# A change to a kernel

A Trainium2 kernel in raw Bass for eight cores. Each change is traced through the code before it is run; then its result is given, and at the end why.

## The inputs

From the reference program:

~~~python
kernel_name = 'mk_seq_preln_d1_jaxref_1024_0ae864'
def setup_inputs(seed: int = 0):
    np.random.seed(seed)
    _w = jnp.asarray
    def _L0_attn_setup():
        import jax, jax.numpy as jnp
        import numpy as np
        D_MODEL = 1024
        SCALE = float(np.sqrt(D_MODEL))
        key = jax.random.key(seed)
        k1, k2, k3 = jax.random.split(key, 3)
        input_data = jax.random.normal(k1, (4, 2048, D_MODEL), dtype=jnp.float32)
        qk = jax.random.normal(k2, (D_MODEL, D_MODEL), dtype=jnp.float32) / SCALE
        ov = jax.random.normal(k3, (D_MODEL, D_MODEL), dtype=jnp.float32) / SCALE
        return {'input_data': input_data, 'qk': qk, 'ov': ov}
    _L0_attn_in = _L0_attn_setup()
    def _L0_ffn_setup():
        import jax, jax.numpy as jnp
        import numpy as np
        from jax import lax
        DIM = 1024
        N_EXPERTS = 16
        TOPK = 4
        N_GROUPS = 4
        TOPK_GROUPS = 2
        ROUTE_SCALE = 1.0
        INTER = 512
        SHARED_INTER = 2 * INTER
        def _gate(x, gate_w):
            T = x.shape[0]
            logits = x @ gate_w.T
            scores = jax.nn.softmax(logits.astype(jnp.float32), axis=-1)
            original_scores = scores
            g = scores.reshape(T, N_GROUPS, N_EXPERTS // N_GROUPS)
            group_scores = g.max(axis=-1)
            _, gidx = lax.top_k(group_scores, TOPK_GROUPS)
            gmask = jnp.zeros_like(group_scores).at[jnp.arange(T)[:, None], gidx].set(1.0)
            masked = (g * gmask[..., None]).reshape(T, N_EXPERTS)
            _, indices = lax.top_k(masked, TOPK)
            weights = jnp.take_along_axis(original_scores, indices, axis=1)
            weights = weights * ROUTE_SCALE
            return (weights.astype(x.dtype), indices)
        key = jax.random.key(seed)
        ks = jax.random.split(key, 8)
        s = lambda fan_in: 1.0 / np.sqrt(fan_in)
        return {'x': jax.random.normal(ks[0], (2, 1024, DIM), dtype=jnp.float32), 'gate_w': jax.random.normal(ks[1], (N_EXPERTS, DIM), dtype=jnp.float32) * s(DIM), 'w1': jax.random.normal(ks[2], (N_EXPERTS, DIM, INTER), dtype=jnp.float32) * s(DIM), 'w2': jax.random.normal(ks[3], (N_EXPERTS, INTER, DIM), dtype=jnp.float32) * s(INTER), 'w3': jax.random.normal(ks[4], (N_EXPERTS, DIM, INTER), dtype=jnp.float32) * s(DIM), 'ws1': jax.random.normal(ks[5], (DIM, SHARED_INTER), dtype=jnp.float32) * s(DIM), 'ws2': jax.random.normal(ks[6], (SHARED_INTER, DIM), dtype=jnp.float32) * s(SHARED_INTER), 'ws3': jax.random.normal(ks[7], (DIM, SHARED_INTER), dtype=jnp.float32) * s(DIM)}
    _L0_ffn_in = _L0_ffn_setup()
    _d = {
        "L0_attn_input_data": _L0_attn_in["input_data"],
        "L0_attn_qk": _L0_attn_in["qk"],
        "L0_attn_ov": _L0_attn_in["ov"],
        "L0_ffn_gate_w": _L0_ffn_in["gate_w"],
        "L0_ffn_w1": _L0_ffn_in["w1"],
        "L0_ffn_w2": _L0_ffn_in["w2"],
        "L0_ffn_w3": _L0_ffn_in["w3"],
        "L0_ffn_ws1": _L0_ffn_in["ws1"],
        "L0_ffn_ws2": _L0_ffn_in["ws2"],
        "L0_ffn_ws3": _L0_ffn_in["ws3"],
    }
    _x0 = _d["L0_attn_input_data"]
    _d["L0_attn_input_data"] = jax.random.normal(jax.random.fold_in(jax.random.key(seed), 1), (2, 8192, 1024), dtype=_x0.dtype)
    del _x0
    return _d
~~~

## The kernel

This version passes the check below. Parts that the changes do not touch are left out, as marked.

~~~python
import contextlib
import numpy as np
import concourse.bass as bass
import concourse.mybir as mybir
from concourse.bass_utils import run_bass_kernel_spmd
F32 = mybir.dt.float32
BF16 = mybir.dt.bfloat16
I32 = mybir.dt.int32
U32 = mybir.dt.uint32
AF = mybir.ActivationFunctionType
ALU = mybir.AluOpType
AX = mybir.AxisListType
D = 1024
SEQ = 8192
NSLOT = 16
NT = NSLOT * 128
NPANEL = 8
PKT = 8
# ... lines 19 to 24 left out
NTH = NT // TCH
GT = 16 * NSLOT
TOPK = 4
NTILE = (TOPK * NT + NEXP * 127) // 128
NROW = NTILE * 128
NW = NEXP * 128
WCOL = 12288
# ... lines 32 to 38 stand in the diff
    return STREAM[i % NSTR] + i // NSTR
TAB = {}
# ... lines 41 to 45 left out
JOBS = []
for _p in range(NPANEL):
    for _m in range(2 * _p, NSLOT):
        JOBS.append((_p, _m))
FIRST = [next(j for j, (p, m) in enumerate(JOBS) if p == q) for q in range(NPANEL)] + [len(JOBS)]
NUNIT = NSLOT + NPANEL * PKT
NQ = 32
NCONV = NEXP * WCOL // CVW
UNITS = [("own", k) for k in range(4)]
for _k in range(4):
    UNITS += [("own", 4 + _k), ("key", 2 * _k), ("key", 2 * _k + 1)]
NFRONT = len(UNITS)
UNITS += [("own", _k) for _k in range(8, NSLOT)] + [("key", _k) for _k in range(PKT, NPANEL * PKT)]
# ... lines 59 to 64 left out
TURNS = [n for n in range(NUNIT) if ON_PE[n]]
TURN_DMA = [n for n in range(NUNIT) if not ON_PE[n]]
def finish_at(m):
    return FIRST[m // 2] + m % 2 if m >= 2 else 14 + m
def attention_order():
# ... lines 70 to 93 left out
    def after(j):
        for m in range(NSLOT):
            d = j - finish_at(m)
            if d == 3:
                order.append(("fnorm", m))
            elif d == 4:
                order.append(("ftp", m))
            elif d == 5:
                order.append(("fov", m))
# ... lines 103 to 106 left out
    for j in range(len(JOBS)):
        order.append(("qk", j))
# ... lines 109 to 112 left out
        if j >= 2:
            order.append(("pv", j - 2))
        if 1 <= j < 9:
            order += [("q", 15 + 2 * j), ("qe", 15 + 2 * j)]
        while nu < NUNIT and UNIT_JOB[nu] <= j:
            order.append(("unit", nu))
# ... lines 119 to 124 left out
    j = len(JOBS)
    order += [("ll", j - 1), ("pt", j - 1), ("pv", j - 2)]
    after(j)
    order.append(("pv", j - 1))
# ... lines 129 to 141 stand in the diff
BANK = [use for use in ORDER if use[0] in ("tp", "ftp") or (use[0] == "q" and use[1] >= 16)]
BANK = [use for use in BANK if use[0] != "tp" or use[1] >= NFRONT]
STGB = [n % 5 if n < NFRONT else n % 3 for n in range(NUNIT)]
STGN = [STGB[:n + 1].count(STGB[n]) for n in range(NUNIT)]
STGP = [max([q for q in range(n) if STGB[q] == STGB[n]], default=-1) for n in range(NUNIT)]
QENG = ["A" if g < 16 or g % 2 == 0 else "V" for g in range(NQ)]
QA = [QENG[:g].count("A") for g in range(NQ + 1)]
QV = [QENG[:g].count("V") for g in range(NQ + 1)]
VBUF = [0, 1, 0, 1, 2, 0, 1, 2]
SUSERS = [(what, k) for what, k in ORDER if what in ("qk", "fov")]
SUIX = {use: i for i, use in enumerate(SUSERS)}
class Once:
# ... lines 154 to 156 left out
    def wait_ge(self, sem, value):
        if value > self.got.get(sem.name, 0):
            self.eng.wait_ge(sem, value)
            self.got[sem.name] = value
def _bcast(ap, inner):
    return bass.AP(ap.tensor, ap.offset, [list(ap.ap[0]), list(ap.ap[1]), [0, inner]])
def b3(a, inner):
    return a.rearrange("p (a b) -> p a b", b=inner)
def build_program():
    nc = bass.Bass("TRN2", target_bir_lowering=False)
    x_seq = nc.dram_tensor("x_seq", [SEQ, D], F32, kind="ExternalInput").ap()
    x_own = nc.dram_tensor("x_own", [NSLOT, 128, D], F32, kind="ExternalInput").ap()
# ... lines 169 to 180 left out
    with contextlib.ExitStack() as stk:
        def sem(name):
            return stk.enter_context(nc.semaphore(name))
# ... lines 184 to 195 left out
        STG2 = sb("STG2", [128, D], F32, attn)
        XOWNF = sb("XOWNF", [128, D], F32, attn)
        FT = sb("FT", [128, D], BF16, attn)
        MASKBB = sb("MASKBB", [128, 512], BF16, attn)
        def acc(m):
            return ACC[:, m * D:(m + 1) * D]
        def smc(c, n=1):
            return SM[:, c:c + n]
        def stg(n):
# ... lines 205 to 212 left out
        def lncell(n, k, count=1):
            at = [32, 40, 96, 104][n % 4] + k
            return SM[:, at:at + 1] if count == 1 else SM[:, at:at + 9:8]
        Q = sb("Q", [128, 8 * NT], BF16, attn)
# ... lines 217 to 225 left out
        PS_S = [ps("PS_SE", [128, 1024], F32, pan), ps("PS_SO", [128, 1024], F32, pan)]
# ... lines 227 to 232 left out
        consts_set, cv_done = sem("consts_set"), sem("cv_done")
        idb_in, mask_in, ovb_in = sem("idb_in"), sem("mask_in"), sem("ovb_in")
        qkb_in = [sem(f"qkb_in{i}") for i in range(4)]
        o_tp, o_ev = sem("o_tp"), sem("o_ev")
        s13_in, s2_in = [sem("s13_in0"), sem("s13_in1")], [sem("s2_in0"), sem("s2_in1")]
        x_ld = [sem(f"x_ld{i}") for i in range(5)]
        u_stat, u_scale, u_norm = sem("u_stat"), sem("u_scale"), sem("u_norm")
        xt_in = [sem(f"xt_in{i}") for i in range(8)]
        q_mm, q_evv, q_eva = sem("q_mm"), sem("q_evv"), sem("q_eva")
# ... lines 242 to 248 stand in the diff
        def kslice(buf, dch, lo, n):
            return KP[buf][:, dch * 1024 + lo: dch * 1024 + lo + n]
        def vslice(p, kt, lo, n):
# ... lines 252 to 257 stand in the diff
                return ROWS[:, (k % 4) * D:(k % 4 + 1) * D]
            return vslice(k // PKT, k % PKT, 0, 1024)
        def unit_cols(n):
            kind, k = UNITS[n]
            if kind == "own":
                at = ((k // 4) % 2) * 4096
                return b3(XLNT[:, at: at + 4096], 512)[:, :, (k % 4) * 128:(k % 4 + 1) * 128]
            kt = k % PKT
            return b3(KP[(k // PKT) % 2][:, :], 1024)[:, :, kt * 128:(kt + 1) * 128]
        def turn_out(n):
            return PSPT if n < NFRONT and n % 2 else PSTP
        def rows_free(w, k):
# ... lines 270 to 275 stand in the diff
        def q_taken(w, g):
# ... lines 277 to 280 left out
        def width(j):
            p, m = JOBS[j]
# ... lines 283 to 285 left out
        def last_job(m):
            return FIRST[m // 2] + m % 2
# ... lines 288 to 293 left out
        def bank_free(w, use):
# ... lines 295 to 298 left out
            elif what == "q":
# ... lines 300 to 302 left out
        def cols_free(w, n):
            kind, k = UNITS[n]
            if kind == "own":
                if k >= 8:
                    w.wait_ge(q_mm, 8 * (k // 4 - 1))
            elif k >= 2 * PKT:
                w.wait_ge(qk_done, FIRST[k // PKT - 1])
        def s_free(w, k):
            if k >= 2:
# ... lines 312 to 314 left out
                else:
                    w.wait_ge(f_add, n + 1)
        def att_sync(s):
            w = Once(s)
            def transpose(n):
                w.wait_ge(u_norm, n + 1)
# ... lines 321 to 325 left out
            for what, n in LOADS:
# ... lines 327 to 335 stand in the diff
                    src = x_own[k] if kind == "own" else x_seq[k * 128:(k + 1) * 128, :]
                    s.dma_start(stg(n), src).then_inc(x_ld[STGB[n]], 16)
        def att_gpsimd(g):
# ... lines 339 to 344 left out
            for q in range(4):
                cols = slice(q * 2048, (q + 1) * 2048)
                w.wait_ge(u_norm, 2 * q)
# ... lines 348 to 350 left out
            for what, k in ORDER:
# ... lines 352 to 354 left out
                elif what == "qk":
                    due += CONV_RATE[JOBS[k][0]] if k >= 2 else 0.0
                    while c < min(NCONV, int(due)):
                        w.wait_ge(qk_done, k + 1)
                        convert(g, c)
                        c += 1
                    if k == len(JOBS) - 4:
                        w.wait_ge(pv_done, FIRST[6])
                        g.dma_start(WS[0][:, 0:8192], w_img[NEXP][:, 0:8192]).then_inc(s13_in[0], 16)
                    elif k == len(JOBS) - 1:
                        w.wait_ge(u_norm, NUNIT)
                        g.dma_start(WS[0][:, 8192:WCOL], w_img[NEXP][:, 8192:WCOL]).then_inc(s2_in[0], 16)
                        w.wait_ge(qk_done, FIRST[7])
                        g.dma_start(WS[1][:, 0:8192], w_img[NEXP + 1][:, 0:8192]).then_inc(s13_in[1], 16)
        def convert(g, c):
            n, lo = c // 6, (c % 6) * CVW
            src = w_img[n][:, lo: lo + CVW]
            rows = slice(n * 128, (n + 1) * 128)
            dst = wb13[rows, lo: lo + CVW] if lo < 8192 else wb2[rows, lo - 8192: lo - 8192 + CVW]
            g.dma_start(dst, src).then_inc(cv_done, 16)
        def att_vector(v):
            w = Once(v)
            w.wait_ge(consts_set, 4)
            def unit(u):
                w.wait_ge(x_ld[STGB[u]], 16 * STGN[u])
                w.wait_ge(u_norm, u - 3)
                w.wait_ge(u_stat, 4 * u)
                v.bn_stats(BST[:, 0:6], stg(u)[:, 0:512]).then_inc(u_stat, 1)
                v.bn_stats(BST[:, 6:12], stg(u)[:, 512:1024]).then_inc(u_stat, 1)
                w.wait_ge(u_stat, 4 * u + 2)
                at = [32, 40, 96, 104][u % 4]
                v.bn_aggr(SM[:, at:at + 2], BST[:, :]).then_inc(u_stat, 1)
                w.wait_ge(u_stat, 4 * u + 3)
                v.tensor_scalar(lncell(u, NMEAN), lncell(u, MEAN), -1.0, None, ALU.mult).then_inc(u_stat, 1)
            def tp(n):
                w.wait_ge(o_tp, TURNS.index(n) + 1)
                cols_free(w, n)
                v.tensor_copy(unit_cols(n), b3(turn_out(n)[:, :], 128)).then_inc(o_ev, 1)
            def softmax(j):
                p, m = JOBS[j]
                par, ext = j % 2, width(j)
                S = PS_S[SUIX[("qk", j)] % 2]
                w.wait_ge(qk_done, j + 1)
                w.wait_ge(nm_done, j - 1)
                v.reduce_max(smc(C_NRM + par), S[:, 0:ext], axis=AX.X, negate=True).then_inc(mx_done, 1)
# ... lines 400 to 411 left out
            def ll(j):
                p, m = JOBS[j]
# ... lines 414 to 421 left out
            def pv(j):
                p, m = JOBS[j]
                w.wait_ge(pv_done, j + 1)
                if p == 0:
                    if m >= 10:
                        w.wait_ge(q_mm, NQ)
                    v.tensor_copy(acc(m), PS_PV[:, :]).then_inc(ac_done, 1)
                else:
                    w.wait_ge(ac_done, FIRST[p])
                    v.scalar_tensor_tensor(acc(m), acc(m), smc(C_ALPHA + j % 3), PS_PV[:, :],
                                           ALU.mult, ALU.add).then_inc(ac_done, 1)
            def fnorm(m):
                w.wait_ge(ll_done, last_job(m) + 1)
                w.wait_ge(f_norm, m - 1)
# ... lines 436 to 444 stand in the diff
                v.bn_stats(FST[:, 0:6], acc(m)[:, 0:512]).then_inc(f_bn, 1)
                v.bn_stats(FST[:, 6:12], acc(m)[:, 512:1024]).then_inc(f_bn, 1)
                w.wait_ge(f_bn, 3 * m + 2)
                v.bn_aggr(MV[:, 2 * m: 2 * m + 2], FST[:, :]).then_inc(f_bn, 1)
            for what, k in ORDER:
                if what == "unit":
                    unit(k)
                elif what == "te":
                    tp(k)
                elif what == "qe":
# ... lines 455 to 458 left out
                elif what == "qk":
                    softmax(k)
                elif what == "ll":
                    ll(k)
                elif what == "pv":
                    pv(k)
                elif what == "fnorm":
                    fnorm(k)
                elif what == "fov":
                    fov(k)
        def att_scalar(s):
            w = Once(s)
            w.wait_ge(consts_set, 4)
            def scales(u, count, before):
                w.wait_ge(u_stat, 4 * (u + count))
                s.activation(lncell(u, LNV, count), lncell(u, VAR, count), AF.Ln,
                             bias=CONST[:, 2:3]).then_inc(u_scale, 1)
                w.wait_ge(u_scale, before + 1)
                s.activation(lncell(u, RSTD, count), lncell(u, LNV, count), AF.Exp,
# ... lines 478 to 483 left out
            def norm(u):
# ... lines 485 to 489 left out
                elif k >= 4:
                    w.wait_ge(o_tp, UIX[("own", k - 4)] + 1)
                s.activation(unit_row(u), stg(u), AF.Identity, scale=lncell(u, RSTD),
                             bias=lncell(u, NMR)).then_inc(u_norm, 1)
# ... lines 494 to 505 left out
            def softmax(j):
                p, m = JOBS[j]
                par, ext = j % 2, width(j)
                S = PS_S[SUIX[("qk", j)] % 2]
# ... lines 510 to 525 left out
            def fnorm(m):
                w.wait_ge(ac_done, last_job(m) + 1)
                w.wait_ge(f_rl, m + 1)
                w.wait_ge(f_tp, m)
                w.wait_ge(u_norm, NFRONT)
                s.activation(FB[:, :], acc(m), AF.Identity, scale=smc(C_RL + m % 2)).then_inc(f_norm, 1)
            def ftp(m):
                w.wait_ge(f_tp, m + 1)
                w.wait_ge(f_mm, m)
                s.copy(FT[:, :], PSTP[:, :]).then_inc(f_tev, 1)
# ... lines 536 to 554 left out
        def att_tensor(t):
            w = Once(t)
            w.wait_ge(idb_in, 16)
            def tp(n):
                w.wait_ge(u_norm, n + 1)
# ... lines 560 to 567 left out
            def qproj(g):
# ... lines 569 to 576 left out
                for dch in range(8):
                    at = (sg % 2) * 4096 + dch * 512
# ... lines 579 to 581 left out
            def qk(j):
                p, m = JOBS[j]
                k = SUIX[("qk", j)]
                S = PS_S[k % 2]
# ... lines 586 to 599 left out
                ins.then_inc(qk_done, 1)
# ... lines 601 to 621 left out
            def ftp(m):
                w.wait_ge(f_norm, m + 1)
# ... lines 624 to 628 left out
            def fov(m):
# ... lines 630 to 639 left out
                ins.then_inc(f_mm, 1)
            for what, k in ORDER:
# ... lines 642 to 647 left out
                elif what == "pt":
                    pt(k)
                elif what == "pv":
                    pv(k)
                elif what == "ftp":
                    ftp(k)
                elif what == "fov":
# ... lines 655 to 665 left out
        XF = sb("XF", [128, 8 * NT], BF16)
# ... lines 667 to 670 left out
        XLO = sb("XLO", [128, 2048], BF16)
# ... lines 672 to 675 left out
        LOG = sb("LOG", [128, GT], F32)
        EXPS = sb("EXPS", [128, GT], F32)
        GSC = sb("GSC", [128, GT], F32)
        POSI = sb("POSI", [128, TOPK * NSLOT], I32)
# ... lines 680 to 686 stand in the diff
        WIXF, EI, TRIF = SCR[:, 0:2 * NTILE], SCR[:, 1280:1280 + NTILE], SCR[:, D + 128:D + 256]
        XRL = WB1[:, 6 * D:12 * D]
        HOTB, HOTJ, TOKV = WB1[:, 0:2048], WB1[:, 2048:2048 + 16 * NTILE], WB1[:, 3328:3328 + 32 * NTILE]
        GWF, POSF = SCR[:, D:D + 128], SCR[:, D:D + TOPK * NSLOT]
# ... lines 691 to 703 left out
        LOP = ps("LOP", [128, 1024], BF16, low)
# ... lines 705 to 715 left out
        NX = NTILE + NSH
        def tab(name):
            at, n = TAB[name]
# ... lines 719 to 723 left out
        def xfs(dch, m):
            at = (m // 4) * 4096 + dch * 512 + (m % 4) * 128
# ... lines 726 to 728 left out
        def xlo(lane):
            return XLO[:, lane * D:(lane + 1) * D]
# ... lines 731 to 738 left out
        def four(buf, m, n):
            return buf[:, (m % 4) * n:(m % 4) * n + n]
# ... lines 741 to 751 left out
        gw_in, tab_in = sem("gw_in"), sem("tab_in")
        gw_split, t_const = sem("gw_split"), sem("t_const")
        t_ln, t_norm, t_split = sem("t_ln"), sem("t_norm"), sem("t_split")
        t_hi, t_hiev, t_lo, t_loev = sem("t_hi"), sem("t_hiev"), sem("t_lo"), sem("t_loev")
        g_mm, g_log = sem("g_mm"), sem("g_log")
        r_step, r_log, r_exp, r_sel = sem("r_step"), sem("r_log"), sem("r_exp"), sem("r_sel")
        r_rank, r_pos, r_wix = sem("r_rank"), sem("r_pos"), sem("r_wix")
        xn_out, sh_out = [sem(f"xn_out{i}") for i in range(6)], sem("sh_out")
        hot_b, hot_j, tokv, sort_mm, tok_set = sem("hot_b"), sem("hot_j"), sem("tokv"), sem("sort_mm"), sem("tok_set")
        s_h1, s_h3, s_silu, s_mul = sem("s_h1"), sem("s_h3"), sem("s_silu"), sem("s_mul")
        s_y, z_ev = sem("s_y"), sem("z_ev")
        x_in = [sem(f"x_in{i}") for i in range(4)]
        w13_in = [sem(f"w13_in{i}") for i in range(4)]
        w2_in = [sem(f"w2_in{i}") for i in range(4)]
        x_tp, x_ev, h1_mm, h3_mm = sem("x_tp"), sem("x_ev"), sem("h1_mm"), sem("h3_mm")
        h_silu, h_mul, a_tp, a_ev = sem("h_silu"), sem("h_mul"), sem("a_tp"), sem("a_ev")
        y_mm, y_ev0, y_ev1 = sem("y_mm"), sem("y_ev0"), sem("y_ev1")
        xs_ev, as_ev, as_mm, z_mm = sem("xs_ev"), sem("as_ev"), sem("as_mm"), sem("z_mm")
        y_out = [sem(f"y_out{i}") for i in range(4)]
# ... lines 771 to 777 stand in the diff
            s.dma_start(TRIF, tabs[:, NTAB - 128:NTAB]).then_inc(tab_in, 16)
            for m in range(NSLOT):
# ... lines 780 to 792 left out
            for m in range(NSLOT):
                s.wait_ge(c_add, TOPK * m + TOPK)
                s.wait_ge(z_ev, 2 * m + 2)
                s.dma_start(out_d[m], acc(m)).then_inc(o_out[m % 4], 16)
            for q in range(4):
                s.wait_ge(o_out[q], 16 * NSLOT // 4)
        def ffn_gpsimd(g):
            w = Once(g)
            last = g.to_reg(NW - 1)
            g.memset(ONES[:, :], 1.0).then_inc(t_const, 1)
            w.wait_ge(tab_in, 32)
            g.dma_start(WBS[1][:, 8192:WCOL], w_img[NEXP + 1][:, 8192:WCOL]).then_inc(s2_in[1], 16)
            def rows(i):
                if i == 0:
                    w.wait_ge(tok_set, 1)
                    for q in range(6):
                        w.wait_ge(xn_out[q], 16 * ((NSLOT - q + 5) // 6))
                if i >= 4:
                    w.wait_ge(x_tp, i - 3)
                    w.wait_ge(x_in[i % 4], 16 * (i // 4))
                if i >= NTILE:
                    m = NFS + i - NTILE
                    g.dma_start(xin(i), xn_d[m * 128:(m + 1) * 128, :]).then_inc(x_in[i % 4], 16)
                    return
                j = tile_of(i)
                g.indirect_dma_start(xin(i), None, xn_d,
                                     bass.IndirectOffsetOnAxis(ap=TOK[:, j:j + 1], axis=0)).then_inc(x_in[i % 4], 16)
            def weights(i, name):
# ... lines 821 to 824 left out
                if i == 0:
                    w.wait_ge(s_h3, NHB)
# ... lines 827 to 829 left out
                elif i < 4:
                    w.wait_ge(s_h3, NHB) if name == "w13" else w.wait_ge(s_y, 2 * NFS)
# ... lines 832 to 845 left out
                ix = bass.IndirectOffsetOnAxis(ap=WIX[:, j:j + 1], axis=0)
# ... lines 847 to 855 left out
            for i in range(4):
                rows(i)
# ... lines 858 to 862 left out
            for i in range(NTILE):
                rows(i + 4)
# ... lines 865 to 868 left out
            rows(NTILE + 4)
            for q in range(4):
                w.wait_ge(y_out[q], 16 * ((NTILE - q + 3) // 4))
# ... lines 872 to 879 stand in the diff
                                     bass.IndirectOffsetOnAxis(ap=POSI[:, k * NSLOT + m:k * NSLOT + m + 1], axis=0)).then_inc(g_in[n % NG], 16)
        def ffn_vector(v):
# ... lines 882 to 884 left out
            v.tensor_copy(GW[:, 0:128], GWF).then_inc(gw_split, 1)
            w.wait_ge(gw_split, 1)
            v.tensor_sub(GW[:, 128:256], GWF, GW[:, 0:128]).then_inc(gw_split, 1)
# ... lines 888 to 890 left out
            v.tensor_copy(TRIB[:, :], TRIF).then_inc(t_const, 1)
            def split(m):
# ... lines 893 to 896 left out
                v.tensor_copy(xrow(m), scr(lane)).then_inc(t_split, 1)
# ... lines 898 to 903 stand in the diff
                              YP[:, (m % 2) * 512:(m % 2) * 512 + 16]).then_inc(g_log, 1)
            def mul(k):
                w.wait_ge(s_silu, k + 1)
                w.wait_ge(s_h3, k + 1)
                w.wait_ge(s_y, 8 * (k // 8 - 1))
                v.tensor_mul(APR[k // 8][:, (k % 8) * 512:(k % 8 + 1) * 512], sil(k),
                             H3[k % 2][:, :]).then_inc(s_mul, 1)
            c_done = 0
            def zadd(tt):
                for h in range(2):
                    if tt < NFS:
                        w.wait_ge(s_y, 2 * tt + h + 1)
                    else:
                        w.wait_ge(z_mm, 2 * (tt - NFS) + h + 1)
                    v.tensor_add(acc(tt)[:, h * 512:(h + 1) * 512], acc(tt)[:, h * 512:(h + 1) * 512],
                                 YP[:, h * 512:(h + 1) * 512]).then_inc(z_ev, 1)
            split(0)
# ... lines 921 to 930 stand in the diff
                nonlocal n
                i.then_inc(r_step, 1)
                n += 1
                w.wait_ge(r_step, n)
            rmax, rsum = ROWM[:, 0:NSLOT], ROWM[:, NSLOT:2 * NSLOT]
            w.wait_ge(g_log, NSLOT)
            step(v.reduce_max(rmax, b3(LOG[:, :], 16), axis=AX.X, negate=True))
            v.tensor_tensor(b3(LOG[:, :], 16), b3(LOG[:, :], 16), _bcast(rmax, 16), ALU.add).then_inc(r_log, 1)
            w.wait_ge(r_exp, 1)
            step(v.reduce_sum(rsum, b3(EXPS[:, :], 16), axis=AX.X))
# ... lines 941 to 947 stand in the diff
            wa4, wc4 = (spread(x, (16, NSLOT), (4, 4), (1, 4)) for x in (WA, WC))
# ... lines 949 to 951 left out
            step(v.tensor_tensor(WA, WA, WC, ALU.add))
# ... lines 953 to 978 stand in the diff
            step(v.reduce_sum(TE, b3(WA, 16), axis=AX.X))
# ... lines 980 to 986 stand in the diff
            step(v.reduce_sum(EI, b3(PROD[:, 0:16 * NTILE], 16), axis=AX.X))
# ... lines 988 to 991 left out
            step(i)
# ... lines 993 to 1000 stand in the diff
            step(v.tensor_tensor(b3(PROD[:, 0:TOPK * GT], GT), b3(ONEHOT[:, :], GT),
                                 spread(WC, (0, TOPK), (1, GT)), ALU.mult))
            step(v.reduce_sum(POSF, b3(PROD[:, 0:TOPK * GT], 16), axis=AX.X))
# ... lines 1004 to 1006 left out
            step(v.tensor_copy(JTF, JT))
# ... lines 1008 to 1015 stand in the diff
                v.tensor_tensor(b3(four(HOTB, m, 512), 128), spread(tab("i128"), (0, TOPK), (1, 128)),
                                spread(PMF[:, m:m + 1], (NSLOT, TOPK), (0, 128)), ALU.is_equal).then_inc(hot_b, 1)
                v.tensor_tensor(b3(four(HOTJ, m, 4 * NTILE), NTILE), spread(tab("i128"), (0, TOPK), (1, NTILE)),
                                spread(JTF[:, m:m + 1], (NSLOT, TOPK), (0, NTILE)), ALU.is_equal).then_inc(hot_j, 1)
# ... lines 1020 to 1027 stand in the diff
            v.tensor_copy(TOK[:, :], TOKF).then_inc(tok_set, 1)
            w.wait_ge(r_pos, 1)
# ... lines 1030 to 1037 stand in the diff
                v.tensor_copy(two(XT, i, 1024), XTP[:, :]).then_inc(x_ev, 1)
            def combine(upto):
                nonlocal c_done
                while c_done < min(upto, TOPK * NSLOT):
                    n = c_done
                    m, k = n // TOPK, n % TOPK
                    w.wait_ge(g_in[n % NG], 16 * (n // NG + 1))
                    w.wait_ge(z_ev, 2 * NFS if m < NFS else 2 * m + 2)
                    w.wait_ge(c_add, n)
                    v.scalar_tensor_tensor(acc(m), gbuf(n), CK[:, k * NSLOT + m:k * NSLOT + m + 1], acc(m),
                                           ALU.mult, ALU.add).then_inc(c_add, 1)
                    c_done += 1
            xev(0)
            for i in range(NIT + 1):
# ... lines 1052 to 1064 left out
                    w.wait_ge(y_out[(i - 1) % 4], 16 * ((i - 1) // 4))
                    v.tensor_copy(ys(i - 1)[:, 0:512], YP[:, 0:512]).then_inc(y_ev0, 1)
# ... lines 1067 to 1073 stand in the diff
            rstd = smc(C_RSTD, NSLOT)
            nmr = smc(C_NMR, NSLOT)
            s.activation(rstd, MV[:, 1:2 * NSLOT:2], AF.Ln, bias=CONST[:, 2:3]).then_inc(t_ln, 1)
            w.wait_ge(t_ln, 1)
            s.activation(rstd, rstd, AF.Exp, scale=CONST[:, 1:2]).then_inc(t_ln, 1)
            w.wait_ge(t_ln, 3)
# ... lines 1080 to 1087 stand in the diff
                at = (m // 4) * 4096
# ... lines 1089 to 1096 stand in the diff
                s.activation(sil(k), H1[k % 2][:, :], AF.Silu).then_inc(s_silu, 1)
            norm(0)
            for m in range(NSLOT):
# ... lines 1100 to 1107 stand in the diff
                w.wait_ge(hot_j, m + 1)
                w.wait_ge(sort_mm, m - 3)
                w.wait_ge(tab_in, 32)
# ... lines 1111 to 1117 stand in the diff
            def x_evict(q):
                w.wait_ge(x_tp, q + 1)
                w.wait_ge(h3_mm, last_item(q - 2) + 1)
                s.copy(two(XT, q, 1024), XTP[:, :]).then_inc(xs_ev, 1)
            for i in range(NIT + 1):
                if i > NTILE:
# ... lines 1124 to 1128 left out
                    s.copy(two(AT, i - 1, 512), ATP[:, :]).then_inc(as_ev, 1)
                if i < NIT:
                    w.wait_ge(h1_mm, i + 1)
                    w.wait_ge(h_mul, i - 1)
                    w.wait_ge(s_mul, NHB)
                    s.activation(sil(i), H1[i % 2][:, :], AF.Silu).then_inc(h_silu, 1)
                if 1 <= i <= NTILE:
                    w.wait_ge(y_mm, 2 * (i - 1) + 2)
                    w.wait_ge(y_out[(i - 1) % 4], 16 * ((i - 1) // 4))
                    s.copy(ys(i - 1)[:, 512:1024], YP[:, 512:1024]).then_inc(y_ev1, 1)
                if i + 1 < NIT and i + 1 >= NTILE and (i + 1 - NTILE) % 2 == 0:
                    x_evict(x_of(i + 1))
        def ffn_tensor(t):
            w = Once(t)
            w.wait_ge(gw_split, 2)
            def tp(m):
# ... lines 1145 to 1152 left out
                w.wait_ge(t_loev, m)
# ... lines 1154 to 1156 left out
                i.then_inc(t_lo, 1)
            def logits(m):
                lane = m % 2
                w.wait_ge(t_hiev, m + 1)
                w.wait_ge(t_loev, m + 1)
# ... lines 1162 to 1171 left out
            def shared_up(k):
                g, b = k // 8, k % 8
                half, ich = b // 4, b % 4
                w.wait_ge(s13_in[half], 16)
                w.wait_ge(t_hiev, 4 * g + 4)
                w.wait_ge(s_silu, k - 1)
                w.wait_ge(s_mul, k - 1)
                for ps_h, mm, off in ((H1[k % 2], s_h1, 0), (H3[k % 2], s_h3, 4096)):
                    for dch in range(8):
                        lo = off + dch * 512 + ich * 128
                        at = g * 4096 + dch * 512
                        i = t.matmul(ps_h[:, :], WBS[half][:, lo: lo + 128], XF[:, at: at + 512],
                                     start=(dch == 0), stop=(dch == 7))
                    i.then_inc(mm, 1)
            def shared_down(tt):
                g, q = tt // 4, tt % 4
                w.wait_ge(g_log, NSLOT)
                w.wait_ge(s_mul, 8 * g + 8)
                w.wait_ge(s2_in[0], 16)
                w.wait_ge(s2_in[1], 16)
                for h in range(2):
                    w.wait_ge(z_ev, 2 * (tt - 1) + h + 1)
                    for b in range(8):
                        lo = 8192 + (b % 4) * 1024 + h * 512
                        at = b * 512 + q * 128
                        i = t.matmul(YP[:, h * 512:(h + 1) * 512], APR[g][:, at: at + 128],
                                     WBS[b // 4][:, lo: lo + 512], start=(b == 0), stop=(b == 7))
                    i.then_inc(s_y, 1)
            def ranks():
                w.wait_ge(r_sel, 1)
                w.wait_ge(t_const, 2)
                w.wait_ge(t_loev, NSLOT)
                t.matmul(RANK[:, 0:GT], TRIB[:, :], SELB[:, :], start=True, stop=False)
                for m in range(NSLOT - 1):
                    t.matmul(RANK[:, (m + 1) * 16:GT], ONES[:, :],
                             spread(SELB[:, m * 16:m * 16 + 1], (0, NSLOT - 1 - m), (1, 16)),
                             start=False, stop=(m == NSLOT - 2))
                for m in range(NSLOT):
                    i = t.matmul(RANK[:, GT:GT + 16], ONES[:, :], SELB[:, m * 16:(m + 1) * 16],
                                 start=(m == 0), stop=(m == NSLOT - 1))
                i.then_inc(r_rank, 1)
            for m in range(NSLOT):
# ... lines 1214 to 1221 stand in the diff
                w.wait_ge(tokv, 2 * m + 2)
                for k in range(TOPK):
                    i = t.matmul(SORT, four(HOTB, m, 512)[:, k * 128:(k + 1) * 128],
# ... lines 1225 to 1241 stand in the diff
                w.wait_ge(xs_ev, i - NTILE)
                for dch in range(8):
# ... lines 1244 to 1255 left out
            def up(i):
# ... lines 1257 to 1260 left out
                w.wait_ge(s_silu, NHB)
                w.wait_ge(s_mul, NHB)
# ... lines 1263 to 1270 left out
            def z_down(i):
# ... lines 1272 to 1275 left out
                for h in range(2):
                    if half == 0:
                        w.wait_ge(y_ev1 if h else y_ev0, NTILE)
                        w.wait_ge(z_ev, 2 * (NFS + s - 1) + h + 1)
# ... lines 1280 to 1288 left out
            def down(i):
                w.wait_ge(a_ev, i + 1)
                w.wait_ge(w2_in[i % 4], 16 * (i // 4 + 1))
                w.wait_ge(z_ev, 2 * NFS)
# ... lines 1293 to 1327 left out
def kernel(L0_attn_input_data, L0_attn_qk, L0_attn_ov, L0_ffn_gate_w,
# ... lines 1329 to 1349 left out
    def put(name, rows):
        at, n = TAB[name]
# ... lines 1352 to 1378 left out
~~~

## The check

Each version is built for the chip and then run in the instruction-level simulator with its race detector on. The run must end, and the outputs must be finite and agree with the reference within bounds. A version can fail by a data race, a semaphore race, a deadlock, NaN or inf, wrong values, a read of memory that it has not written, or a refusal by the build. The simulator fills memory that was never written with NaN and refuses most reads of bytes that still belong to an earlier tile.

## Change 1, to the kernel above

~~~diff
--- before.py
+++ after.py
@@ -32,7 +32,7 @@
 CVW = 2048
 FAR = 65536.0
 NSTR = 4
-NFS = 8
+NFS = 0
 NSH = NSLOT - NFS
 STREAM = [sum((NTILE - q + NSTR - 1) // NSTR for q in range(r)) for r in range(NSTR)]
 def tile_of(i):
@@ -129,13 +129,18 @@
     for d in range(1, 6):
         after(j + d)
     return order
+OWN_IN = ["x", "q0", "x", "q0", "x", "q0", "x", "x", "x", "q8", "x", "q8", "q10", "x", "q8", "stg"]
+OWN_TURN = [OWN_IN[:m + 1].count(OWN_IN[m]) for m in range(NSLOT)]
+OWN_PREV = [max([q for q in range(m) if OWN_IN[q] == OWN_IN[m]], default=-1) for m in range(NSLOT)]
 def load_order():
     events = [((UNIT_JOB[n - 3] + 0.6 if n >= NFRONT + 3 else -2, 0, n), "load") for n in range(NUNIT)]
     for n in TURN_DMA:
         kind, k = UNITS[n]
         free = FIRST[k // PKT - 1] if kind == "key" and k >= 2 * PKT else 0
         events.append(((max(UNIT_JOB[n] + 0.5, free), 1, n), "turn"))
-    events += [((finish_at(m) + 4.2, 2, m), "own") for m in range(NSLOT)]
+    for m in range(NSLOT):
+        free = finish_at(OWN_PREV[m]) + 5.3 if OWN_PREV[m] >= 0 else 0
+        events.append(((max(free, min(finish_at(m) + 1.2, len(JOBS) - 3.5 + 0.5 * (m - 13))), 2, m), "own"))
     return [(what, at[2]) for at, what in sorted(events)]
 ORDER = attention_order()
 LOADS = load_order()
@@ -242,7 +247,8 @@
         qk_done, mx_done, nm_step, nm_done = sem("qk_done"), sem("mx_done"), sem("nm_step"), sem("nm_done")
         al_done, ex_done, ll_done = sem("al_done"), sem("ex_done"), sem("ll_done")
         pt_done, pt_ev, pv_done, ac_done = sem("pt_done"), sem("pt_ev"), sem("pv_done"), sem("ac_done")
-        f_in, f_rl, f_norm, f_mm, f_add = sem("f_in"), sem("f_rl"), sem("f_norm"), sem("f_mm"), sem("f_add")
+        f_rl, f_norm, f_mm, f_add = sem("f_rl"), sem("f_norm"), sem("f_mm"), sem("f_add")
+        f_in = {buf: sem(f"f_in_{buf}") for buf in ("x", "q0", "q8", "q10", "stg")}
         f_bn, f_tp, f_tev = sem("f_bn"), sem("f_tp"), sem("f_tev")
         def qsl(dch, lo, n):
             return Q[:, dch * NT + lo: dch * NT + lo + n]
@@ -252,6 +258,13 @@
             if VBUF[p] == 2:
                 return Q[:, kt * NT + lo: kt * NT + lo + n]
             return VP[VBUF[p]][:, kt * 1024 + lo: kt * 1024 + lo + n]
+        def own_row(m):
+            if OWN_IN[m] == "x":
+                return b3(XOWNF[:, :], 128)
+            if OWN_IN[m] == "stg":
+                return b3(STG2[:, :], 128)
+            at = int(OWN_IN[m][1:]) * 64
+            return b3(Q[:, :].bitcast(F32), NT // 2)[:, :, at:at + 128]
         def unit_row(n):
             kind, k = UNITS[n]
             if kind == "own":
@@ -270,6 +283,7 @@
             p = k // PKT
             if VBUF[p] == 2 and p < 6:
                 w.wait_ge(qk_done, FIRST[3] + 2)
+                w.wait_ge(f_add, 6)
             elif p >= 2:
                 last = max(q for q in range(p) if VBUF[q] == VBUF[p])
                 w.wait_ge(pv_done, FIRST[last + 1])
@@ -327,9 +341,17 @@
                 if what == "turn":
                     transpose(n)
                 elif what == "own":
-                    w.wait_ge(f_add, n)
                     w.wait_ge(u_norm, NFRONT)
-                    s.dma_start(XOWNF[:, :], x_own[n]).then_inc(f_in, 16)
+                    w.wait_ge(f_add, OWN_PREV[n] + 1)
+                    if OWN_IN[n] == "q0":
+                        w.wait_ge(qk_done, last_job(1) + 1)
+                    elif OWN_IN[n] == "q8":
+                        w.wait_ge(qk_done, last_job(9) + 1)
+                    elif OWN_IN[n] == "q10":
+                        w.wait_ge(qk_done, last_job(11) + 1)
+                    elif OWN_IN[n] == "stg":
+                        w.wait_ge(u_norm, NUNIT)
+                    s.dma_start(own_row(n), b3(x_own[n], 128)).then_inc(f_in[OWN_IN[n]], 16)
                 else:
                     kind, k = UNITS[n]
                     w.wait_ge(u_norm, STGP[n] + 1)
@@ -436,9 +458,9 @@
                 v.reciprocal(smc(C_RL + m % 2), smc(C_LL + m)).then_inc(f_rl, 1)
             def fov(m):
                 S = PS_S[SUIX[("fov", m)] % 2]
-                w.wait_ge(f_in, 16 * (m + 1))
+                w.wait_ge(f_in[OWN_IN[m]], 16 * OWN_TURN[m])
                 w.wait_ge(f_mm, m + 1)
-                v.tensor_add(acc(m), XOWNF[:, :], S[:, :]).then_inc(f_add, 1)
+                v.tensor_add(b3(acc(m), 128), own_row(m), b3(S[:, :], 128)).then_inc(f_add, 1)
                 w.wait_ge(f_add, m + 1)
                 w.wait_ge(f_bn, 3 * m)
                 w.wait_ge(u_stat, 4 * NUNIT if m >= 14 else 0)
@@ -680,7 +702,7 @@
         TOK = sb("TOK", [128, NTILE], I32)
         CK = sb("CK", [128, TOPK * NSLOT], F32)
         WIX = sb("WIX", [128, NTILE], I32)
-        MS, SELF, ONEHOT, SELB = LOG, EXPS, XLO[:, 0:TOPK * GT], XLO[:, 1024:1024 + GT]
+        MS, SELF2, ONEHOT, SELB = LOG, EXPS[:, :].bitcast(BF16), XLO[:, 0:TOPK * GT], XLO[:, 1024:1024 + GT]
         SMALL = XLO[:, 1280:2048].bitcast(F32)
         GMAX, GSEL = SMALL[:, 0:64], SMALL[:, 64:128]
         ROWM, EXPT = SMALL[:, 128:160], SMALL[:, 160:224]
@@ -771,7 +793,6 @@
         g_in, c_add = [sem(f"g_in{i}") for i in range(NG)], sem("c_add")
         o_out = [sem(f"o_out{i}") for i in range(4)]
         NHB = 2 * NFS
-        EARLY = 4
         def ffn_sync(s):
             s.dma_start(GWF, gwt_img).then_inc(gw_in, 16)
             s.dma_start(TABS[:, :], tabs[:, 0:NTAB - 128]).then_inc(tab_in, 16)
@@ -872,8 +893,8 @@
             w.wait_ge(y_mm, 2 * NTILE)
             for n in range(TOPK * NSLOT):
                 m, k = n // TOPK, n % TOPK
-                if n in (6, 12, 18):
-                    rows(NTILE + 5 + (n - 6) // 6)
+                if n >= 18 and n % 5 == 3 and NTILE + 5 + (n - 18) // 5 < NX:
+                    rows(NTILE + 5 + (n - 18) // 5)
                 w.wait_ge(c_add, n - NG + 1)
                 w.wait_ge(g_in[n % NG], 16 * (n // NG))
                 g.indirect_dma_start(gbuf(n), None, ys_d,
@@ -898,6 +919,9 @@
                 w.wait_ge(t_split, 2 * m + 1)
                 w.wait_ge(g_mm, m - 1)
                 v.tensor_sub(xlo(lane), scr(lane), xrow(m)).then_inc(t_split, 1)
+            def lo_evict(m):
+                w.wait_ge(t_lo, m + 1)
+                v.tensor_copy(xlo(m % 2), LOP[:, :]).then_inc(t_loev, 1)
             def take_logits(m):
                 w.wait_ge(g_mm, m + 1)
                 v.tensor_copy(LOG[:, m * 16:(m + 1) * 16],
@@ -921,10 +945,9 @@
             for m in range(NSLOT):
                 if m + 1 < NSLOT:
                     split(m + 1)
+                lo_evict(m)
                 if m >= 1:
                     take_logits(m - 1)
-                if m >= NSLOT - EARLY:
-                    mul(m - (NSLOT - EARLY))
             take_logits(NSLOT - 1)
             n = 0
             def step(i):
@@ -941,7 +964,6 @@
             step(v.reciprocal(rsum, rsum))
             step(v.tensor_tensor(b3(GSC[:, :], 16), b3(EXPS[:, :], 16), _bcast(rsum, 16), ALU.mult))
             step(v.reduce_max(GMAX[:, :], b3(GSC[:, :], 4), axis=AX.X))
-            mul(4)
             mine = spread(GMAX[:, 0:1], (4, NSLOT), (1, 4), (0, 4))
             other = spread(GMAX[:, 0:1], (4, NSLOT), (0, 4), (1, 4))
             before = spread(tab("lt4"), (0, NSLOT), (4, 4), (1, 4))
@@ -953,26 +975,21 @@
             step(v.reduce_sum(GSEL[:, :], b3(WA, 4), axis=AX.X))
             step(v.tensor_scalar(GSEL[:, :], GSEL[:, :], 2.0, None, ALU.is_lt))
             step(v.tensor_tensor(b3(MS[:, :], 4), b3(GSC[:, :], 4), _bcast(GSEL[:, :], 4), ALU.mult))
-            mul(5)
             for m in range(NSLOT):
                 i = v.max(TOP8[:, m * 8:(m + 1) * 8], MS[:, m * 16:(m + 1) * 16])
             step(i)
-            mul(6)
             for m in range(NSLOT):
                 i = v.max_index(IDX8[:, m * 8:(m + 1) * 8], TOP8[:, m * 8:(m + 1) * 8],
                                 MS[:, m * 16:(m + 1) * 16])
             step(i)
             step(v.tensor_copy(IDXF, IDX8))
-            mul(7)
             for k in range(TOPK):
                 i = v.tensor_tensor(b3(ONEHOT[:, k * GT:(k + 1) * GT], 16),
                                     spread(tab("i128"), (0, NSLOT), (1, 16)),
                                     spread(IDXF[:, k:k + 1], (8, NSLOT), (0, 16)), ALU.is_equal)
             step(i)
-            mul(8)
-            step(v.reduce_sum(SELF[:, :], ONEHOT[:, :].rearrange("p (k x) -> p x k", k=TOPK), axis=AX.X))
-            v.tensor_copy(SELB[:, :], SELF[:, :]).then_inc(r_sel, 1)
-            mul(9)
+            step(v.tensor_add(SELF2, ONEHOT[:, 0:2 * GT], ONEHOT[:, 2 * GT:4 * GT]))
+            v.tensor_add(SELB[:, :], SELF2[:, 0:GT], SELF2[:, GT:2 * GT]).then_inc(r_sel, 1)
             w.wait_ge(r_rank, 1)
             step(v.tensor_copy(TOT, RANK[:, GT:GT + 16]))
             step(v.tensor_tensor(b3(WA, 16), _bcast(TOT, 16), spread(tab("j16"), (0, 16), (1, 16)), ALU.is_gt))
@@ -980,7 +997,6 @@
             step(v.tensor_tensor(b3(WA, 16), b3(tab("lt16"), 16), spread(TE, (0, 16), (1, 16)), ALU.mult))
             step(v.reduce_sum(START, b3(WA, 16), axis=AX.X))
             step(v.tensor_tensor(END, START, TE, ALU.add))
-            mul(10)
             wrow, wsame = WIXF[:, 0:NTILE], WIXF[:, NTILE:2 * NTILE]
             step(v.tensor_tensor(b3(PROD[:, 0:16 * NTILE], 16), spread(END, (0, NTILE), (1, 16)),
                                  spread(tab("i128"), (1, NTILE), (0, 16)), ALU.is_le))
@@ -993,8 +1009,6 @@
             step(v.scalar_tensor_tensor(wrow[:, 1:NTILE], wsame[:, 1:NTILE], FAR, wrow[:, 1:NTILE],
                                         ALU.mult, ALU.add))
             v.tensor_copy(WIX[:, :], wrow).then_inc(r_wix, 1)
-            mul(11)
-            mul(12)
             w.wait_ge(r_wix, 1)
             step(v.scalar_tensor_tensor(b3(WC, 16), spread(START, (0, NSLOT), (1, 16)), 128.0,
                                         b3(RANK[:, 0:GT], 16), ALU.mult, ALU.add))
@@ -1008,8 +1022,6 @@
             step(v.tensor_copy(PMF, PM))
             step(v.scalar_tensor_tensor(POSF, PMF, float(NTILE), JTF, ALU.mult, ALU.add))
             v.tensor_copy(POSI[:, :], POSF).then_inc(r_pos, 1)
-            for k in range(13, NHB):
-                mul(k)
             def hot(m):
                 w.wait_ge(sort_mm, m - 3)
                 w.wait_ge(tokv, 2 * (m - 3))
@@ -1020,8 +1032,6 @@
             w.wait_ge(r_step, n)
             for m in range(NSLOT):
                 hot(m)
-                if m % 4 == 3:
-                    zadd(m // 4)
             w.wait_ge(sort_mm, NSLOT)
             step(v.tensor_scalar(TOKF, SORT[:, NTILE:2 * NTILE], 128.0, None, ALU.mult))
             step(v.tensor_tensor(TOKF, TOKF, SORT[:, 0:NTILE], ALU.add))
@@ -1030,8 +1040,6 @@
             step(v.tensor_tensor(b3(PROD[:, 0:TOPK * GT], GT), b3(ONEHOT[:, :], GT),
                                  spread(GSC[:, 0:1], (0, TOPK), (1, GT)), ALU.mult))
             step(v.reduce_sum(CK[:, :], b3(PROD[:, 0:TOPK * GT], 16), axis=AX.X))
-            for tt in range(4, NFS):
-                zadd(tt)
             def xev(i):
                 w.wait_ge(x_tp, i + 1)
                 w.wait_ge(h3_mm, i - 1)
@@ -1067,7 +1075,7 @@
                 elif i > NTILE and (i - NTILE) % 2 == 0:
                     zadd(NFS + (i - NTILE) // 2 - 1)
                 if i >= NTILE + 5:
-                    combine(3 * (i - NTILE - 4))
+                    combine(min(3 * (i - NTILE - 4), TOPK * (NFS + (i - NTILE) // 2)))
             combine(TOPK * NSLOT)
         def ffn_scalar(s):
             w = Once(s)
@@ -1080,8 +1088,9 @@
             def norm(m):
                 lane = m % 2
                 w.wait_ge(t_split, 2 * (m - 1))
-                w.wait_ge(gw_split, 2)
-                w.wait_ge(t_const, 2)
+                if m >= 1:
+                    w.wait_ge(gw_split, 2)
+                    w.wait_ge(t_const, 2)
                 s.activation(scr(lane), acc(m), AF.Identity, scale=rstd[:, m:m + 1],
                              bias=nmr[:, m:m + 1]).then_inc(t_norm, 1)
             def evac(m):
@@ -1089,8 +1098,6 @@
                 w.wait_ge(t_hi, m + 1)
                 s.copy(b3(XF[:, at:at + 4096], 512)[:, :, (m % 4) * 128:(m % 4 + 1) * 128],
                        b3(XTP[:, :], 128)).then_inc(t_hiev, 1)
-                w.wait_ge(t_lo, m + 1)
-                s.copy(xlo(m % 2), LOP[:, :]).then_inc(t_loev, 1)
             def silu(k):
                 w.wait_ge(s_h1, k + 1)
                 w.wait_ge(s_mul, k - 1)
@@ -1100,8 +1107,6 @@
                 if m + 1 < NSLOT:
                     norm(m + 1)
                 evac(m)
-                if m >= NSLOT - EARLY:
-                    silu(m - (NSLOT - EARLY))
             w.wait_ge(r_log, 1)
             s.activation(EXPS[:, :], LOG[:, :], AF.Exp).then_inc(r_exp, 1)
             def token_values(m):
@@ -1111,7 +1116,7 @@
                 src, dst = four(HOTJ, m, 4 * NTILE), b3(four(TOKV, m, 8 * NTILE), 2 * NTILE)
                 s.activation(dst[:, :, 0:NTILE], b3(src, NTILE), AF.Identity, scale=tab("p")).then_inc(tokv, 1)
                 s.activation(dst[:, :, NTILE:2 * NTILE], b3(src, NTILE), AF.Identity, scale=float(m)).then_inc(tokv, 1)
-            for k in range(EARLY, NHB):
+            for k in range(NHB):
                 silu(k)
             for m in range(NSLOT):
                 token_values(m)
@@ -1214,8 +1219,6 @@
                 tp(m)
                 if m >= 1:
                     logits(m - 1)
-                if m >= NSLOT - EARLY:
-                    shared_up(m - (NSLOT - EARLY))
             logits(NSLOT - 1)
             def sort(m):
                 w.wait_ge(hot_b, m + 1)
@@ -1225,17 +1228,9 @@
                                  four(TOKV, m, 8 * NTILE)[:, k * 2 * NTILE:(k + 1) * 2 * NTILE],
                                  start=(m == 0 and k == 0), stop=(m == NSLOT - 1 and k == TOPK - 1))
                 i.then_inc(sort_mm, 1)
-            for k in range(EARLY, 10):
-                shared_up(k)
             ranks()
-            for k in range(10, NHB):
-                shared_up(k)
             for m in range(NSLOT):
-                if m % 4 == 0:
-                    shared_down(m // 4)
                 sort(m)
-            for tt in range(4, NFS):
-                shared_down(tt)
             def tp_x(i):
                 w.wait_ge(x_in[i % 4], 16 * (i // 4 + 1))
                 w.wait_ge(x_ev, min(i, NTILE))
~~~

### Trace

1. Hunks in order.
   - `NFS` 8→0, so `NSH` = 16.
   - `OWN_IN`, `OWN_TURN` and `OWN_PREV` are new. `load_order` places the "own" loads by buffer.
   - `f_in` becomes five semaphores.
   - `own_row` is new: XOWNF, STG2, or fp32 views of Q.
   - `rows_free` adds `f_add` 6.
   - The own load on sync gets per-buffer waits. `fov` reads `own_row`.
   - `SELF2` is a bf16 view of EXPS.
   - `EARLY` is removed.
   - The gpsimd combine loop calls `rows` at other values of n.
   - LOP eviction moves from scalar to vector (`lo_evict`).
   - Calls of `mul`, `zadd`, `silu`, `shared_up` and `shared_down` are removed. SELB is summed by two adds.
   - `combine` gets a cap. `norm(0)` drops the waits on `gw_split` and `t_const`.

2. Constants. `NSLOT` = 16, `TOPK` = 4, NT = 2048, GT = 256. `NTILE` = (8192 + 2032) // 128 = 79. `NX = NTILE + NSH` goes from 87 to 95. `NHB` = 0, so waits such as `w.wait_ge(s_h3, NHB)` vanish in `Once`, because 0 > 0 is false. `range(NHB)` is empty.

3. Do the Q views overlap live queries? The view is 8 blocks of 1024 fp32 columns. "q0" starts at 0 and takes 128 fp32, which is bf16 columns 0–255, slots 0 and 1. Those slots have only panel-0 jobs 0 and 1, and the load waits for `qk_done` ≥ `last_job(1) + 1` = 2. "q8" starts at 512 fp32, columns 1024–1279, slots 8 and 9, with last job `FIRST[4]+1`, which is waited for. "q10" covers columns 1280–1535, slots 10 and 11, and waits for `last_job(11)`. No query is lost.

4. Q also holds V rows where `VBUF` is 2: panels 4 and 7, columns 0–1023. That overlaps only "q0", used by m = 1, 3, 5. Panel 4 now waits for `f_add` ≥ 6, which covers the reads of m = 0..5. Columns from 1024 upward lie outside `vslice`. Closed by `w.wait_ge(f_add, 6)`.

5. Own-buffer turns. "x" is used by m = 0, 2, 4, 6, 7, 8, 10, 13; "q0" by 1, 3, 5; "q8" by 9, 11, 14; "q10" by 12; "stg" by 15. `OWN_TURN` numbers them from 1 within each buffer, so `fov` waits for 16 × that number. A reload waits for `f_add` ≥ `OWN_PREV + 1`, so two loads of one buffer never share a semaphore in flight. "stg" waits for `u_norm` ≥ `NUNIT`, when every read of STG2 is over. The DMA's `b3(x_own[n], 128)` and destination are both [128, 8, 128].

6. Does sync stall on its own order? The own event is no earlier than the previous user's `finish_at + 5.3`, while its `fov` is emitted at `finish_at + 5`. For m = 2 that is 14 + 5.3 = 19.3, and its own `fov` comes at 16 + 5 = 21. The load fits between the two.

7. `lo_evict(m)` on vector. It waits for `t_lo` ≥ m+1 and writes `xlo(m % 2)`. `split(m+1)` is ahead of it and waits for `g_mm` ≥ m, which needs `logits(m-1)`, which needs `t_loev` ≥ m, given by `lo_evict(m-1)` one trip earlier. At m = 0 no wait is positive; at m = 15 no split precedes. PE's transposes wait for `t_loev` ≥ m. There is no cycle, and vector may read PSUM.

8. `norm(0)` writes `scr(0)`. GWF and TRIF start at SCR columns D and D + 128. If `scr` uses the obvious D-wide lanes (its body is left out) they lie in lane 1, and `norm(1)` keeps both waits.

9. `SELF2` spans 256 fp32 = 512 bf16 = `2 * GT`, matching `ONEHOT[:, 0:2 * GT]`. The sums of zeros and ones are exact. EXPS was already read into GSC, which now holds the scores that CK uses. `step` orders the two adds.

10. With the shared work gone, what orders the early loads into `WS[0]`, `WS[1]` and `WBS[1][:, 8192:WCOL]` against the expert weights? Formerly `s_h3` and `s_y` did, through the waits in `shared_up` and `shared_down`. Those thresholds are now 0. The Trainium skill's DMA page says two DMAs of one queue are not ordered in their writes, so a race is possible. The slot choice and other waits of `weights` are in left-out lines, so this stays undecided.

11. Now the row loads, which must cover x items 0 to `NX - 1` = 94. The first loop gives `rows(0..3)`. `for i in range(NTILE): rows(i + 4)` gives 4..82. `rows(NTILE + 4)` gives 83. The rest must come from the combine loop.

12. Before the change, `n in (6, 12, 18)` gave 84, 85 and 86, exactly up to NX − 1 = 86. So the printed calls were the complete set, and left-out lines had no further item to load.

13. After the change, n runs from 0 to 63 with `n >= 18 and n % 5 == 3`: 18, 23, 28, 33, 38, 43, 48, 53, 58, 63. That is ten values. `NTILE + 5 + (n - 18) // 5` gives 84 at n = 18, 89 at n = 43, and 79 + 5 + 9 = 93 at n = 63. Eleven items, 84..94, are needed. Item 94 would need n = 68, which the loop never reaches. The guard `< NX` only limits; it adds nothing. After the loop `ffn_vector` begins.

14. Is item 94 needed? It loads m = `NFS + i - NTILE` = 15, the last slot of the shared expert. `tp_x(94)` waits for `x_in[2]` ≥ 16 × (94 // 4 + 1) = 384. Items 2, 6, ..., 90 are 23 loads, so the semaphore stops at 368. PE waits for ever.

15. Consequences. No `z_mm` comes for slot 15, so `zadd(15)` cannot run and `z_ev` stops at 30. `combine(64)` at m = 15 waits for `z_ev` ≥ 32. Sync's output for m = 15 waits for `z_ev` 32 as well. No other engine increments `x_in`. The cap 4 × ((i − NTILE) // 2) in `combine` does not help: it holds vector back and loads nothing.

16. Weighing. The missing eleventh row load is certain on every schedule and ends in a hang late in the FFN. The possible weight-buffer race would be met earlier, but it rests on unseen lines. The forecast is a deadlock, with a data race the next possibility.

Verdict before the run: it deadlocks (chance of passing: 4 in 100).

### Result

The version deadlocked.

~~~text
DeadlockException: Deadlock detected!
simulate(): machine quiescent with 5 timeline(s) still parked — deadlock:
  Core 0: PE is stuck at I-17271 (EventSemaphore, just before kernel.py:1239): x_in2 (Sem197) is 368 and must be >= 384. Everything found on this core that adds to it has run; PL I-9002 (DMACopy, kernel.py:836) is the last in program order.
  Core 0: ACT is stuck at I-11761 (EventSemaphore, just before kernel.py:1126): x_tp (Sem207) is 94 and must be >= 95. PE I-17279 (Matmult, kernel.py:1239) would add 1, but comes 8 instructions after I-17271, where PE is stuck.
  Core 0: SP is stuck at I-9400 (EventSemaphore, just before kernel.py:817): c_add (Sem242) is 56 and must be >= 60. DVE I-10909 (TensorScalarPtr, kernel.py:1055) would add 1, but comes 11 instructions after I-10898, where DVE is stuck; 7 more instructions would add to it.
  Core 0: DVE is stuck at I-10898 (EventSemaphore, just before kernel.py:1068): h_silu (Sem211) is 109 and must be >= 110. ACT I-11769 (Activation, kernel.py:1139) would add 1, but comes 8 instructions after I-11761, where ACT is stuck; 1 more instruction would add to it.
  Core 0: PL is stuck at I-17384 (EventSemaphore, just after kernel.py:900): barrier_Pool_Activation_PE_DVE_SP_gather (Sem96) is 0 and must be >= 4. ACT I-17375 (Drain, just after kernel.py:1134) would add 1, but comes 19 instructions after I-11761, where ACT is stuck; 3 more instructions would add to it.
~~~

## Trying a fix

Steps 11 to 14 found this fault: ten calls of `rows` in the combine loop where eleven are needed. The message's PE line fits: `x_in2` is 368 and must reach 384. A repair must issue item 94 (`NX - 1`), placed after the last gather, a point where Pool went on to its barrier.

~~~diff
--- before.py
+++ after.py
@@ -900,4 +900,5 @@
                 g.indirect_dma_start(gbuf(n), None, ys_d,
                                      bass.IndirectOffsetOnAxis(ap=POSI[:, k * NSLOT + m:k * NSLOT + m + 1], axis=0)).then_inc(g_in[n % NG], 16)
+            rows(NX - 1)
         def ffn_vector(v):
             w = Once(v)
~~~

The added load needs `x_tp` 91 and `x_in[2]` 368; the message shows 94 and 368, so Pool can issue it and PE gets 384. Its buffer is protected by the same waits as before. The risk is a second fault: the early loads of shared weights, which step 10 left undecided, or one in the last slots that no run has reached. The first run ended in no race report, which favours a pass. Chance of passing: 83 in 100.

The patched version passed the check.

The run confirms the count: with `rows(NX - 1)` after the loop the program ends and its outputs agree; the patched version was not run on a chip. It cures the fault. It gives up issuing the last row load among the gathers, and it ties the call to a loop that supplies exactly ten. The loop condition is the other place: starting at 13, with both offsets changed, would give eleven trips, which was not run.

## Why change 1 failed

The rule is the code's own arithmetic: with `NFS` = 0 the row loads of `NSH` = 16 slots must all come from the calls of `rows`, and, as the calls ahead of the combine loop end at `NTILE + 4`, every one from `NTILE + 5` to `NX - 1` has to be supplied by the combine loop or, as in the patched version, by a call after it. Before the change three explicit values of n did that exactly. A chip would hang too, since no instruction in the program adds the missing count (not run).

The trace in hindsight. The forecast was right, by the real cause. Steps 11 to 14 decided it.

One detail of step 15 is false: `z_ev` does not reach 30. Vector is held in what is likely trip i = 109 (the waiting line is left out), ahead of that trip's `zadd(14)` and `combine`. The 56 in `c_add` is the cap of trip 108. So `z_ev` likely stands at 28, and SP is held at slot 14, before it reaches m = 15. The verdict does not depend on it.

Step 10, on the early weight loads, rested on left-out lines. The patched version leaves them as they were and passed, so no detector report arose there, which settles nothing about a chip. Step 12 inferred from the old count that the printed calls were complete; the message, which finds no addition outstanding for PE's semaphore, confirms it. Step 8 guessed the layout of `scr`; the patched version keeps it. In step 7, "At m = 0 no wait is positive" holds for the wait on `g_mm` in `split(1)`, but not for every wait: `lo_evict(0)` waits for `t_lo` 1, and `split(1)` for `t_split` 3. The verdict does not depend on it.

To carry over. When a constant changes how many items a second loop must issue between its own trips, list the trips that satisfy the condition up to the loop's end and compare the last item issued with the last item awaited; an upper guard cannot add a missing trip.
